# A change to a kernel

A Trainium2 kernel in raw Bass. Each change is traced through the code before it is run; then its result is given, and at the end why.

## The inputs

From the reference program:

~~~python
kernel_name = 'mk_gnn_resnorm_d4_gnn_r32_0ad430'
~~~

The reference program's inputs, by name, type and shape:

~~~text
x: float32 [3125, 128]
src: int32 [53125]
dst: int32 [53125]
edge_attr_20: float32 [53125, 20]
edge_attr_64: float32 [53125, 64]
edge_weight: float32 [53125]
L0_gnn_eps: float32 [4]
L0_gnn_W1: float32 [4, 32, 128]
L0_gnn_b1: float32 [4, 32]
L0_gnn_g1: float32 [4, 32]
L0_gnn_bt1: float32 [4, 32]
L0_gnn_W2: float32 [4, 32, 32]
L0_gnn_b2: float32 [4, 32]
L0_gnn_g2: float32 [4, 32]
L0_gnn_bt2: float32 [4, 32]
L0_gnn_W3: float32 [4, 128, 32]
L0_gnn_b3: float32 [4, 128]
L1_gnn_W1: float32 [128, 320]
L1_gnn_b1: float32 [128]
L1_gnn_W2: float32 [128, 128]
L1_gnn_b2: float32 [128]
L1_gnn_U1: float32 [128, 256]
L1_gnn_c1: float32 [128]
L1_gnn_U2: float32 [128, 128]
L1_gnn_c2: float32 [128]
L2_gnn_W1: float32 [3, 128, 256]
L2_gnn_W2: float32 [3, 256, 128]
L2_gnn_gamma: float32 [3, 256]
L2_gnn_beta: float32 [3, 256]
L2_gnn_t: float32 [3]
L3_gnn_W_in: float32 [128, 128]
L3_gnn_b_in: float32 [128]
L3_gnn_W_f: float32 [128, 20]
L3_gnn_b_f: float32 [128]
L3_gnn_W_out: float32 [128, 128]
L3_gnn_b_out: float32 [128]
~~~

## The kernel

This version passes the check below. Parts that the changes do not touch are left out, as marked.

~~~python
import numpy as np
import concourse.bass as bass
import concourse.mybir as mybir
from contextlib import ExitStack
F32, BF16, F16 = mybir.dt.float32, mybir.dt.bfloat16, mybir.dt.float16
I32, I16 = mybir.dt.int32, mybir.dt.int16
ALU = mybir.AluOpType
ACT = mybir.ActivationFunctionType
AX = mybir.AxisListType
N = 3125
E = 53125
D = 128
# ... lines 13 to 28 left out
PIECES = [(j, j * PW, min(PW, N - j * PW)) for j in range((N + PW - 1) // PW)]
# ... lines 30 to 32 left out
GL, GH = 4, 32
FE, FR = 64, 20
ROW = 24
ONE_C, RCUT_C, DST_C, SRC_C = 20, 21, 22, 23
AL, AH = 3, 256
# ... lines 38 to 43 left out
EW, PAIR = 128, 2
PAIRS = -(-E // (PAIR * EW))
TP = PAIRS // 2
MW = 64
MT = -(-N // MW)
VISITS = PAIRS + MT - 1
KB, RING, LAG = 3, 4, 2
EDGE_VISITS, SLOTS, DEPTH = PAIRS + NT - 1, 8, 4
assert PAIRS == 2 * TP and VISITS == 256 and EDGE_VISITS % 8 == 0 and N - (MT - 1) * MW < MW
RW = 6
class Steps:
    def __init__(self, eng, sem, base=0, apart=False):
        self.eng, self.sem, self.base, self.n, self.apart = eng, sem, base, 0, apart
# ... lines 57 to 71 left out
def build(nc, a, out):
    ctx = ExitStack()
    with ctx, nc.allow_non_contiguous_dma(reason="small columns"):
        used, held = {}, []
        def sem(name):
            used[name] = used.get(name, 0) + 1
            held.append(nc.alloc_semaphore(f"{name}_{used[name]}"))
            return held[-1]
# ... lines 80 to 86 left out
        work = ctx.enter_context(nc.sbuf_tensor("work", [128, 4 * N], F32))
# ... lines 88 to 91 left out
        ps = ctx.enter_context(nc.psum_tensor("ps", [128, 8, 512], F32))
        T = [work[:, k * N:(k + 1) * N] for k in range(4)]
# ... lines 94 to 99 left out
        x_kept = nc.dram_tensor("x_kept", (D, N), F32, kind="Internal").ap()
# ... lines 101 to 122 left out
def prepare(G, keep):
    nc, a, sem, work, ranges, ident, ps = (G[k] for k in ("nc", "a", "sem", "work", "ranges", "ident", "ps"))
# ... lines 125 to 148 left out
    before, rest = w_(P, P, BF16), w_(P, P, BF16)
    ident16 = ident[:, :].bitcast(BF16).rearrange("p (c t) -> p c t", t=2)[0:CR, 0:CR, 1]
    s_rows, s_load, s_const, s_v = sem("rows_loaded"), sem("sources_loaded"), sem("constants_ready"), sem("vector_step")
# ... lines 152 to 158 left out
    with nc.Block() as block:
        @block.sync
        def _(eng):
            eng.dma_start(dst_i, a["dst"].rearrange("(r c) -> r c", r=CR)).then_inc(s_rows, 16)
            eng.dma_start(src_i, a["src"].rearrange("(r c) -> r c", r=CR)).then_inc(s_rows, 16)
# ... lines 164 to 168 left out
        def _(eng):
            imprecise = dict(allow_small_or_imprecise_dtypes=True)
            step = Steps(eng, s_p)
            for out, size in ((lo, 0), (up, 1)):
                eng.iota(out, pattern=[[WN, NW]], base=WN * size, channel_multiplier=0,
                         **imprecise).then_inc(s_const, 1)
            eng.iota(chunk_id, pattern=[[1, CJ]], base=1, channel_multiplier=CJ, **imprecise).then_inc(s_const, 1)
            eng.iota(bin_id, pattern=[[1, NB]], base=0, channel_multiplier=0, **imprecise).then_inc(s_const, 1)
            eng.iota(base_w, pattern=[[WBASE, NW]], base=0, channel_multiplier=0, **imprecise).then_inc(s_const, 1)
            eng.iota(win_id, pattern=[[1, NW + 1]], base=0, channel_multiplier=0, **imprecise).then_inc(s_const, 1)
            eng.memset(ident[:, :], 0.0)
            eng.memset(rest, 1.0).then_inc(s_const, 1)
            step(eng.memset(before, 1.0))
            eng.affine_select(out=ident[:, :], in_=ident[:, :], compare_op=ALU.not_equal, fill=1.0, base=0,
                              pattern=[[-1, 128]], channel_multiplier=1).then_inc(s_const, 1)
            eng.affine_select(out=before, in_=before, compare_op=ALU.is_gt, fill=0.0, base=0,
                              pattern=[[1, P]], channel_multiplier=-1)
            eng.affine_select(out=rest, in_=rest, compare_op=ALU.is_ge, fill=0.0, base=0,
                              pattern=[[-1, P]], channel_multiplier=1).then_inc(s_const, 1)
# ... lines 188 to 199 left out
        def _(eng):
            for b, h in MOVES:
                eng.wait_ge(s_moved, h + 1)
                eng.activation(low_v[:, h * HALF:(h + 1) * HALF], ps[0:P, b + 2, 0:HALF], ACT.Copy).then_inc(s_out, 1)
            eng.activation(low_c[:, 0:NC].rearrange("p (r j) -> p r j", j=CJ),
                           ps[0:P, 1, 0:NC].rearrange("p (j r) -> p r j", j=CJ), ACT.Copy).then_inc(s_out, 1)
            with eng.Fori(0, NB // 2) as i:
                for k in range(2):
                    eng.wait_ge(s_rank, i * 2 + k + 1)
                    eng.activation(earlier[k][:, 0:NC], ps[0:P, 2 * k, 0:NC], ACT.Copy).then_inc(s_early, 1)
        @block.tensor
        def _(eng):
            eng.wait_ge(s_const, 9)
# ... lines 213 to 220 left out
            for b, h in MOVES:
                for j in range(CJ):
                    at = (CJ - 1 - j) * NW + h * HALF
                    for part, bank in ((win16, b), (code16, b), (low16, b + 2)):
                        ins = eng.matmul(ps[0:P, bank, 0:HALF], part[:, j * P:(j + 1) * P], pick[:, at:at + HALF],
                                         start=j == 0 and part is not code16,
                                         stop=j == CJ - 1 and part is not win16, skip_group_check=True)
# ... lines 228 to 236 left out
        def _(eng):
# ... lines 238 to 241 left out
            eng.wait_ge(s_rows, 32)
# ... lines 243 to 247 left out
            eng.wait_ge(s_const, 9)
            step(eng.tensor_scalar(chunk_rev, chunk_id, -1.0, float(NC + 1), ALU.mult, ALU.add))
            h3, g3 = (x[:, 0:NKEY * CJ].rearrange("p (w j) -> p w j", j=CJ) for x in (hit, hit2))
            lo3, up3 = (x.unsqueeze(2).to_broadcast([CR, NKEY, CJ]) for x in (lo, up))
            mn3, mx3 = (cmm[:, k * CJ:(k + 1) * CJ].unsqueeze(1).to_broadcast([CR, NKEY, CJ]) for k in (0, 1))
            id3, rv3 = (x.unsqueeze(1).to_broadcast([CR, NKEY, CJ]) for x in (chunk_id, chunk_rev))
# ... lines 254 to 282 left out
            step(eng.tensor_tensor(g3, chunk_id.unsqueeze(2).to_broadcast([CR, CJ, NW]),
                                   reach.unsqueeze(1).to_broadcast([CR, CJ, NW]), ALU.is_gt))
            step(eng.tensor_reduce(of_win, g3, axis=AX.X, op=ALU.add))
            step(eng.tensor_tensor(gx, win_id.unsqueeze(1).to_broadcast([CR, CJ, NW + 1]),
                                   of_win.unsqueeze(2).to_broadcast([CR, CJ, NW + 1]), ALU.is_equal))
            step(eng.tensor_tensor(hx, gx, ahead.unsqueeze(1).to_broadcast([CR, CJ, NW + 1]), ALU.mult))
# ... lines 289 to 301 left out
            for b, h in MOVES:
                eng.tensor_tensor(key_v[:, h * HALF:(h + 1) * HALF].rearrange("p (v w) -> p v w", w=NW),
                                  ps[0:P, b, 0:HALF].rearrange("p (v w) -> p v w", w=NW),
                                  base_w.unsqueeze(1).to_broadcast([P, F // 2, NW]), ALU.subtract)
# ... lines 306 to 337 left out
def adjacency(G, keep):
    nc, sem, work, ps, adj_all, adj, places, over_d = (
        G[k] for k in ("nc", "sem", "work", "ps", "adj_all", "adj", "places", "over_d"))
# ... lines 341 to 348 left out
    s_const, s_code, s_used, s_kept = sem("constants_ready"), sem("hots_ready"), sem("hots_used"), sem("window_kept")
# ... lines 350 to 360 left out
    with nc.Block() as block:
# ... lines 362 to 367 left out
        def _(eng):
            imprecise = dict(allow_small_or_imprecise_dtypes=True)
            eng.iota(code, pattern=[[1, WCOLS]], base=0, channel_multiplier=0, **imprecise).then_inc(s_const, 1)
            eng.iota(base_w, pattern=[[WBASE, NW]], base=0, channel_multiplier=0, **imprecise).then_inc(s_const, 1)
            eng.memset(adj_all[:, NT * N:NT * N + WN - 5], 0.0).then_inc(s_const, 1)
            eng.iota(low_iota, pattern=[[1, P]], base=0, channel_multiplier=0, **imprecise).then_inc(s_const, 1)
        @block.vector
        def _(eng):
            eng.wait_ge(s_const, 4)
            def body(g, parity, n):
                for k in range(n):
                    eng.wait_ge(s_used, g * GV + k * F + F)
                    at = low3[:, :, bass.ds(g * WG + k, 1)]
                    eng.tensor_tensor(lows[k].rearrange("p (v c) -> p v c", c=P),
                                      low_iota.unsqueeze(1).to_broadcast([P, F, P]), at.to_broadcast([P, F, P]),
# ... lines 383 to 387 left out
            eng.wait_ge(s_kept, NW + 2 * WG)
# ... lines 389 to 406 left out
        def _(eng):
            for _ in range(2 * WG):
                eng.nop(nofuse=True).then_inc(s_kept, 1)
            def body(g, parity, n):
                for k in range(n):
# ... lines 412 to 415 left out
                    eng.activation(out, ps[0:P, parity * WG + k, 0:WCOLS].rearrange("p (s c) -> p s c", c=WN)[:, :, 0:cols],
                                   ACT.Copy).then_inc(s_kept, 1)
            groups(eng, body)
        @block.tensor
        def _(eng):
            for _ in range(GV):
                eng.nop(nofuse=True).then_inc(s_used, 1)
            def body(g, parity, n):
                for k in range(n):
                    eng.wait_ge(s_kept, g * WG + k + 1)
# ... lines 426 to 435 left out
def gin(G):
    nc, a, sem, small, ident, ps, adj, T = (G[k] for k in ("nc", "a", "sem", "small", "ident", "ps", "adj", "T"))
    s_ = Words(small)
    w1, w2, w3 = s_(D, GL * GH), s_(GH, GL * GH), s_(GH, GL * D)
# ... lines 440 to 450 left out
    X, S, zb, h = T[1], T[2], T[3][0:GH, :], T[2][0:GH, :]
# ... lines 452 to 460 left out
    with nc.Block() as block:
        @block.sync
        def _(eng):
            for dst, src in ((T[0], a["x"]), (w1, a["gin_w1"]), (w2, a["gin_w2"]), (w3, a["gin_w3"]),
                             (b3, a["gin_b3"]),
                             (eps, a["gin_eps"].rearrange("(o l) -> o l", o=1).to_broadcast([D, GL]))):
                eng.dma_start(dst, src).then_inc(s_load, 16)
            for i, name in enumerate(("b1", "g1", "bt1", "b2", "g2", "bt2")):
                eng.dma_start(vec[:, i * GL:(i + 1) * GL], a["gin_" + name]).then_inc(s_load, 16)
        @block.vector
        def _(eng):
# ... lines 472 to 484 left out
            with eng.Fori(0, GL) as l:
# ... lines 486 to 488 left out
                eng.tensor_copy(w1l, w1[:, bass.ds(l * GH, GH)])
                eng.tensor_scalar(w1e, w1[:, bass.ds(l * GH, GH)], eps[:, bass.ds(l, 1)], None, ALU.mult)
                eng.tensor_copy(w2l, w2[:, bass.ds(l * GH, GH)])
# ... lines 492 to 524 left out
        def _(eng):
            eng.wait_ge(s_load, 192)
            for j in ACT_P:
                _, c0, cw = PIECES[j]
                eng.activation(X[:, c0:c0 + cw], T[0][:, c0:c0 + cw], ACT.Copy).then_inc(s_xa, 1)
            with eng.Fori(0, GL) as l:
                for b, s0, s1 in halves:
                    eng.wait_ge(s_y, l * 2 + b + 1)
                    eng.activation(parts[:, s0:s1, 0:GH],
                                   ps[0:P, b, 0:(s1 - s0) * GH].rearrange("p (s c) -> p s c", c=GH),
                                   ACT.Copy).then_inc(s_hi, 1)
                for j in ACT_P:
                    _, c0, cw = PIECES[j]
                    eng.wait_ge(s_sum, l * NP + j + 1)
                    eng.activation(S[0:YW - 1, c0:c0 + cw], ps[0:YW - 1, j, 0:cw], ACT.Copy).then_inc(s_sa, 1)
# ... lines 540 to 555 left out
        def _(eng):
            eng.wait_ge(s_merge, 1)
            with eng.Fori(0, GL) as l:
# ... lines 559 to 567 left out
                def tile(s, start, last):
                    for j, c0, cw in PIECES:
# ... lines 570 to 574 left out
                        ins = eng.matmul(ps[0:YW - 1, j, 0:cw], w, m, start=start, stop=last, skip_group_check=True)
# ... lines 576 to 595 left out
def mlp_first(G):
    a, small = G["a"], G["small"]
    s_ = Words(small, PAIR * PAIRS)
    hot_all = s_(EW, 2 * PAIR * MW)
    s_(TP, VISITS)
    done = s_(1, PAIRS, I32)
    last = s_(TP, 2, I32)
    wa, wb = hot_all[:, 0:D], hot_all[:, D:2 * D]
    e3 = a["dst_all"][0:PAIR * EW * PAIRS].rearrange("(g e) -> g e", e=PAIR * EW)[:, PAIR * EW - 1:PAIR * EW]
    loads = ((wa, a["mlp_w1a"]), (wb, a["mlp_w1b"]), (last, e3.rearrange("(p j) e -> p (j e)", j=2)),
             (done, e3.rearrange("g e -> e g")))
    return dict(hot_all=hot_all, done=done, last=last, wa=wa, wb=wb, loads=loads, at=s_.at)
def layernorm(G, save_degree=False, fetch=None, early=None):
    nc, sem, small, ident, ps, T, deg_row = (G[k] for k in ("nc", "sem", "small", "ident", "ps", "T", "deg_row"))
# ... lines 610 to 613 left out
    s_const, s_z, s_mean, s_d, s_sq = (sem(n) for n in ("constants_ready", "residual_added", "mean_ready",
                                                        "centred", "squared"))
    s_var, s_sd, s_inv, s_spread, s_deg = (sem(n) for n in ("variance_ready", "deviation_ready", "inverted",
# ... lines 617 to 619 left out
    with nc.Block() as block:
        @block.sync
        def _(eng):
            if early:
                for dst, src in early["loads"]:
                    eng.dma_start(dst, src).then_inc(s_early, 16)
                eng.wait_ge(s_early, 16 * len(early["loads"]))
            if save_degree:
                eng.dma_start(deg_row[:, :], T[2][3 * GH:3 * GH + 1, :]).then_inc(s_deg, 16)
                eng.wait_ge(s_deg, 16)
# ... lines 630 to 633 left out
        def _(eng):
            eng.memset(epsc, EPS_LN)
            eng.memset(ones, 1.0 / D).then_inc(s_const, 1)
            for j, c0, cw in PIECES:
                eng.tensor_tensor(z[:, c0:c0 + cw], T[0][:, c0:c0 + cw], z[:, c0:c0 + cw], ALU.add).then_inc(s_z, 1)
            if save_degree:
                eng.wait_ge(s_deg, 16)
# ... lines 641 to 645 left out
            for g, tiles in groups:
                c0, c1 = tiles[0] * P, (tiles[-1] + 1) * P
                eng.wait_ge(s_spread, g + 1)
                eng.tensor_tensor(T[0][:, c0:c1], d[:, c0:c1], ps[:, g, 0:c1 - c0], ALU.mult)
        @block.tensor
        def _(eng):
            eng.wait_ge(s_const, 1)
# ... lines 653 to 661 left out
            for g, tiles in groups:
                for i, s in enumerate(tiles):
                    ins = eng.matmul(ps[:, g, i * P:(i + 1) * P], inv[:, s:s + 1].to_broadcast([P, D]),
# ... lines 665 to 667 left out
        def _(eng):
# ... lines 669 to 673 left out
            eng.wait_ge(s_const, 1)
            eng.wait_ge(s_var, 1)
            eng.activation(inv, ps[0:P, 7, 0:NT], ACT.Sqrt, bias=epsc[0:P, :]).then_inc(s_sd, 1)
def edge_mlp(G, first):
    nc, a, sem, work, small, ident, ps, T, p_rows, deg_row, x_kept, pay = (
        G[k] for k in ("nc", "a", "sem", "work", "small", "ident", "ps", "T", "p_rows", "deg_row", "x_kept", "pay"))
    x = T[0]
    groups = [(g, range(4 * g, min(NT, 4 * g + 4))) for g in reversed(range((NT + 3) // 4))]
    quads = [(g, range(4 * g, min(MT, 4 * g + 4))) for g in reversed(range((MT + 3) // 4))]
    NGR, NQ = len(groups), len(quads)
# ... lines 684 to 688 left out
    node, iota = l_(MW, 1), l_(EW, MW)
    QW_AT, R_AT = 4 * N - MT * MW - MT * D, 4 * N - MT * MW
    assert l_.at <= QW_AT
    qw = work[:, QW_AT:R_AT]
    qw3 = qw.rearrange("p (w c) -> p w c", c=D)
    R = work[:, R_AT:4 * N]
    stage = {g: work[0:P, R_AT + 512 * g:R_AT + 512 * g + len(t) * D] for g, t in groups[1:]}
    stage[NGR - 1] = pay[0:P, 0:D]
    HELD = 8
    h_ = Words(work, QW_AT + 2 * D, QW_AT + HELD * D)
# ... lines 699 to 701 left out
    hot_all, done, last, wa, wb = (first[k] for k in ("hot_all", "done", "last", "wa", "wb"))
    hot = [hot_all[:, b * PAIR * MW:(b + 1) * PAIR * MW] for b in range(2)]
    b1 = hot_all[0:MW, 0:D]
    iota_v = Words(small, PAIR * PAIRS + 2 * PAIR * MW)(TP, VISITS)
    visit = iota_v[0:1, :].bitcast(I32)
    done_f = done.bitcast(F32)
# ... lines 708 to 712 left out
    SUM = [ps[:, 4 + b, 0:MW] for b in range(2)]
    PASSED = ps[0:EW, 3, 0:VISITS]
    s_b1, s_kept, s_src, s_dst = (sem(n) for n in ("bias_loaded", "x_kept", "sources_loaded", "targets_loaded"))
    s_const, s_place, s_qw, s_w1e, s_late = (sem(n) for n in (
        "constants_ready", "places_ready", "tile_cleared", "w1e_loaded", "late_w1e_loaded"))
    s_rows, s_p, s_prow, s_qrow, s_q = (sem(n) for n in (
        "p_product", "p_read_out", "p_rows_written", "q_product", "q_read_out"))
    s_t, s_pass, s_count, s_tab, s_f, s_clear = (sem(n) for n in (
        "table_step", "passed_ready", "passed_counted", "visits_ready", "targets_ready", "sums_cleared"))
    s_km = [sem(f"edges_loaded_{b}") for b in range(KB)]
    s_g = [sem(f"rows_gathered_{b}") for b in range(RING)]
    s_ht, s_prod, s_gd, s_add, s_relu, s_hot, s_tot, s_r = (sem(n) for n in (
        "hots_by_node", "preactivation", "groups_gathered", "rows_added", "relu_ready", "hots_by_edge", "pair_summed",
# ... lines 726 to 739 stand in the diff
        at = visit[0:1, max(v, 0):min(v + n, VISITS)]
        _, words = nc.values_load_multi_w_load_instructions(
            at, engines=[eng.engine], min_val=0, max_val=(MT - 1) * 512 + PAIR * (PAIRS - 1),
            skip_runtime_bounds_check_because="each word is made of a pair below PAIRS and a tile below the tile count")
        return dict(zip(range(max(v, 0), min(v + n, VISITS)), words))
    WITHIN = "both parts of a visit's word are bounded by the way the table is made"
    def column_of(word):
        return nc.s_assert_within(word & 511, 0, PAIR * (PAIRS - 1), skip_runtime_bounds_check_because=WITHIN)
    def slot_of(word, slots):
        return nc.s_assert_within(word & (PAIR * (slots - 1)), 0, PAIR * (slots - 1),
                                  skip_runtime_bounds_check_because=WITHIN)
    def tile_of(word):
        return nc.s_assert_within(word >> 9, 0, MT - 1, skip_runtime_bounds_check_because=WITHIN)
# ... lines 753 to 755 left out
        eng.dma_start(p_rows.rearrange("(s p) c -> p s c", p=P)[:, tiles[0]:tiles[-1] + 1, :],
                      stage[g].rearrange("p (s c) -> p s c", c=D)).then_inc(s_prow, 16)
    with nc.Block() as block:
        @block.sync
        def _(eng):
            eng.dma_start(src_i, a["src_all"]).then_inc(s_src, 16)
            for n in range(0, NGR, 2):
                rows_out(eng, n)
# ... lines 764 to 772 stand in the diff
                    words = visits_of(eng, v, 8)
                c, b = column_of(words[v]), v % KB
                if v >= KB:
                    eng.wait_ge(s_prod, v - KB + 1)
                eng.dma_start(kmat[b][0:MW, :].bitcast(I32),
                              a["dst_all"].rearrange("(o e) -> o e", o=1)[:, bass.ds(c * EW, PAIR * EW)]
                              .to_broadcast([MW, PAIR * EW])).then_inc(s_km[b], 16)
                eng.dma_start(kmat[b][MW:128, :],
                              a["edge_attr_64"][:, bass.ds(c * EW, PAIR * EW)]).then_inc(s_km[b], 16)
            eng.wait_ge(s_gd, PAIRS)
            for dst, src in ((w2, a["mlp_w2"]), (u1b, a["mlp_u1b"]), (u1a, a["mlp_u1a"])):
# ... lines 784 to 790 stand in the diff
            eng.wait_ge(s_prod, VISITS)
            eng.dma_start(deg, deg_row).then_inc(s_deg, 16)
            eng.wait_ge(s_r, VISITS)
            eng.dma_start(x, x_kept[:, :]).then_inc(s_back, 16)
        @block.gpsimd
        def _(eng):
            imprecise = dict(allow_small_or_imprecise_dtypes=True)
            eng.iota(group_id, pattern=[[1, 2]], base=0, channel_multiplier=2, **imprecise).then_inc(s_const, 1)
# ... lines 799 to 804 stand in the diff
            eng.iota(iota, pattern=[[1, MW]], base=0, channel_multiplier=0, **imprecise).then_inc(s_place, 1)
            eng.iota(tile_v, pattern=[[1, VISITS]], base=0, channel_multiplier=0, **imprecise).then_inc(s_place, 1)
            eng.wait_ge(s_src, 16)
            eng.wait_ge(s_tab, 1)
            eng.wait_ge(s_prow, 16 * NGR)
            for g in range(PAIRS + LAG):
                if g < PAIRS:
                    if g >= RING:
                        n = eng.value_load(done[0:1, g - RING:g - RING + 1], min_val=1, max_val=VISITS)
# ... lines 814 to 825 left out
        def _(eng):
            step = Steps(eng, s_t)
            def tiles_of(out):
                step(eng.tensor_scalar(out, out, 1.0 / MW, 0.5 / MW - 0.5, ALU.mult, ALU.add))
                step(eng.tensor_scalar(out, out, MAGIC, -MAGIC, ALU.add, ALU.add))
            eng.wait_ge(s_const, 3)
# ... lines 832 to 838 left out
            step(eng.tensor_copy(done_f, done))
            tiles_of(done_f)
            step(eng.scalar_tensor_tensor(done_f, iota_v[0:1, 0:PAIRS], 1.0, done_f, ALU.add, ALU.add))
            step(eng.tensor_copy(done, done_f))
            eng.wait_ge(s_count, 1)
# ... lines 844 to 846 left out
            eng.wait_ge(s_b1, 16)
            eng.wait_ge(s_qw, 1)
            for n, (g, tiles) in enumerate(quads):
                w0, n_w, tall = tiles[0], len(tiles), min(MW, N - tiles[0] * MW)
                eng.wait_ge(s_qrow, n + 1)
                if w0 == 0:
                    eng.wait_ge(s_kept, 16)
                eng.tensor_tensor(qw3[0:tall, w0:w0 + n_w, :],
                                  ps[0:tall, 4 + g % 4, 0:n_w * D].rearrange("p (s c) -> p s c", c=D),
                                  b1[0:tall, :].unsqueeze(1).to_broadcast([tall, n_w, D]), ALU.add).then_inc(s_q, 1)
            eng.wait_ge(s_dst, 16)
            eng.tensor_copy(dst_f, dst_f.bitcast(I32)).then_inc(s_f, 1)
            eng.wait_ge(s_prow, 16 * NGR)
            eng.memset(R, 0.0).then_inc(s_clear, 1)
# ... lines 861 to 864 left out
            step(eng.tensor_scalar(tile_v, tile_v, float(MW), None, ALU.mult))
            eng.nop(nofuse=True).then_inc(s_tab, 1)
            eng.wait_ge(s_clear, 1)
            def by_node(v):
                b = v % KB
                eng.wait_ge(s_km[b], 32 * (v // KB + 1))
                eng.tensor_scalar(kmat[b][0:MW, :], kmat[b][0:MW, :].bitcast(I32), node[:, 0:1], tile_v[0:MW, v:v + 1],
                                  ALU.subtract, ALU.is_equal).then_inc(s_ht, 1)
            def by_edge(v, word):
# ... lines 874 to 876 left out
                for k in range(PAIR):
                    ins = eng.tensor_scalar(hot[v % 2][:, k * MW:(k + 1) * MW], iota, tile_v[:, v:v + 1],
# ... lines 879 to 889 left out
            def collect(v, word):
# ... lines 891 to 893 left out
                r = R[:, bass.ds(tile_of(word) * MW, MW)]
# ... lines 895 to 898 left out
            for v in range(VISITS):
                if v % 8 == 6 and v + 2 < VISITS:
                    words = {k: words[k] for k in words if k >= v - 1}
                    words.update(visits_of(eng, v + 2, 8))
                if v + 1 < VISITS:
                    by_node(v + 1)
                add(v, words[v])
                if v:
                    collect(v - 1, words[v - 1])
                if v + 1 < VISITS:
# ... lines 909 to 933 stand in the diff
        @block.tensor
        def _(eng):
            for n, (g, tiles) in enumerate(groups):
                if n >= 4:
                    eng.wait_ge(s_p, n - 3)
                for i, s in enumerate(tiles):
                    ins = eng.matmul(ps[0:P, g % 4, i * D:(i + 1) * D], x[:, s * P:(s + 1) * P], wa, start=True, stop=True)
                ins.then_inc(s_rows, 1)
            for n, (g, tiles) in enumerate(quads):
                if n >= 4:
                    eng.wait_ge(s_q, n - 3)
                if n == 3:
                    eng.wait_ge(s_p, NGR)
                    eng.wait_ge(s_pass, 1)
                    for j in range(2):
                        tall = TP - j
                        ins = eng.matmul(PASSED, one16[0:tall, :], passed[0:tall, j * VISITS:(j + 1) * VISITS],
                                         start=j == 0, stop=j == 1)
                    ins.then_inc(s_count, 1)
                for i, w in enumerate(tiles):
                    tall = min(MW, N - w * MW)
                    ins = eng.matmul(ps[0:tall, 4 + g % 4, i * D:(i + 1) * D], x[:, w * MW:w * MW + tall], wb,
                                     start=True, stop=True)
# ... lines 957 to 963 stand in the diff
                b, w = v % KB, tile_of(word)
                eng.wait_ge(s_ht, v + 1)
                if v >= 2:
                    eng.wait_ge(s_add, v - 1)
                for k in range(PAIR):
                    ins = eng.matmul(PROD[v % 2][:, k * D:(k + 1) * D], kmat[b][:, k * EW:(k + 1) * EW],
                                     qw[:, bass.ds(w * D, D)], start=True, stop=True)
                ins.then_inc(s_prod, 1)
            def total(v):
# ... lines 973 to 976 left out
                for k in range(PAIR):
                    ins = eng.matmul(SUM[v % 2], rows[v % 2][:, k * D:(k + 1) * D], hot[v % 2][:, k * MW:(k + 1) * MW],
                                     start=k == 0, stop=k == PAIR - 1)
                ins.then_inc(s_tot, 1)
            words = visits_of(eng, 0, 8)
            products(0, words[0])
            for v in range(VISITS):
                if v % 8 == 7 and v + 1 < VISITS:
                    words = visits_of(eng, v + 1, 8)
                if v + 1 < VISITS:
# ... lines 987 to 1005 stand in the diff
def genconv(G):
    nc, a, sem, small, ranges, ident, ps, adj, T, x_kept = (
        G[k] for k in ("nc", "a", "sem", "small", "ranges", "ident", "ps", "adj", "T", "x_kept"))
    pay, places, edge_rows = G["pay"], G["places"], G["edge_rows"]
    acc, x, z, den = T
    h1 = [T[2], T[3]]
    w2 = T[0][:, 0:2 * D].rearrange("p (k c) -> p k c", k=2)
    s_ = Words(small)
# ... lines 1014 to 1016 left out
    w1 = s_(D, AH)
# ... lines 1018 to 1020 left out
    ext, lim, spread, top = s_(D, 2), s_(D, 2), s_(D, 1), s_(D, 1)
# ... lines 1022 to 1033 left out
    s_z, s_e, s_m, s_f = sem("exponents_ready"), sem("exp_ready"), sem("message_ready"), sem("weighted_ready")
# ... lines 1035 to 1043 left out
    s_x, s_xa, s_xv, s_fin, s_back = (sem(n) for n in ("x_product", "x_by_scalar", "x_by_vector", "weights_free",
# ... lines 1045 to 1057 left out
    with nc.Block() as block:
        @block.sync
        def _(eng):
            eng.dma_start(t_all, a["agg_t"].rearrange("(o l) -> o l", o=1).to_broadcast([D, AL])).then_inc(s_t, 16)
# ... lines 1062 to 1082 left out
            eng.dma_start(T[0], x_kept[:, :]).then_inc(s_back, 16)
            eng.wait_ge(s_back, 16)
        @block.gpsimd
        def _(eng):
# ... lines 1087 to 1092 left out
            with eng.Fori(0, AL) as l:
                eng.wait_ge(s_spread, l + 1)
                eng.nop(nofuse=True)
                eng.partition_all_reduce(top, spread, D, bass.bass_isa.ReduceOp.max).then_inc(s_top, 1)
# ... lines 1097 to 1108 left out
        def _(eng):
# ... lines 1110 to 1123 left out
            with eng.Fori(0, AL) as l:
# ... lines 1125 to 1134 left out
                step(eng.tensor_tensor(spread, lim[:, 0:1], lim[:, 1:2], ALU.subtract))
                step(eng.tensor_scalar(spread, spread, BAND - REACH, 1.0 / BAND, ALU.add, ALU.mult))
                eng.tensor_scalar(spread, spread, 0.0, float(1 << 19), ALU.max, ALU.min).then_inc(s_spread, 1)
# ... lines 1138 to 1149 left out
                with eng.Fori(0, count) as b:
# ... lines 1151 to 1153 left out
                    def exponents(c0, c1):
                        zc = z[:, c0:c1]
                        zs(eng.tensor_scalar(zc, x[:, c0:c1], 0.0, t_l, ALU.max, ALU.mult))
                        eng.tensor_scalar(zc, zc, shift_z, 0.0, ALU.add, ALU.min).then_inc(s_z, 1)
                    exponents(0, 2 * P)
                    def message(s, k):
                        n, nf = r * (2 * NT) + NT + s, r * NT + s
                        eng.wait_ge(s_f, nf + 1)
                        eng.tensor_scalar(m, tile_cols(x, s), 0.0, EPS_MSG, ALU.max, ALU.add).then_inc(s_m, 1)
                        eng.wait_ge(s_m, nf + 1)
# ... lines 1164 to 1238 left out
        def _(eng):
            with eng.Fori(0, AL) as l:
                eng.wait_ge(s_fin, l + 1)
                eng.dma_start(w1, a["agg_w1"][:, bass.ds(l * AH, AH)]).then_inc(s_w1, 16)
# ... lines 1243 to 1246 left out
                with eng.Fori(0, count) as b:
# ... lines 1248 to 1253 left out
                    def high(q, s, k, first):
# ... lines 1255 to 1260 left out
                        eng.activation(parts[k][:, 0:D], MISC, ACT.Copy).then_inc(s_hi, 1)
                    for q in range(2):
# ... lines 1263 to 1269 left out
                        if q == 0:
                            for j in ACT_P:
                                _, c0, cw = PIECES[j]
                                eng.wait_ge(s_sum, r * (2 * NP) + j + 2)
                                eng.activation(den[:, c0:c0 + cw], ps[:, j, 0:cw], ACT.Copy).then_inc(s_dena, 1)
                eng.wait_ge(s_h, (l + 1) * NP)
                eng.dma_start(w2, a["agg_w2"][:, bass.ds(l * 2, 2), :]).then_inc(s_w2, 16)
                for k in range(2):
                    for j, c0, cw in PIECES:
                        eng.wait_ge(s_h1, l * (2 * NP) + k * NP + j + 1)
                        eng.activation(h1[k][:, c0:c0 + cw], ps[:, j, 0:cw], ACT.Copy).then_inc(s_h1o, 1)
# ... lines 1281 to 1293 left out
        def _(eng):
# ... lines 1295 to 1297 left out
            with eng.Fori(0, AL) as l:
# ... lines 1299 to 1304 left out
                with eng.Fori(0, count) as b:
                    r = before + b
                    for q in range(2):
# ... lines 1308 to 1312 left out
                        def products(s, k, first, last):
                            n = r * (2 * NT) + q * NT + s
                            eng.wait_ge(s_parts, n + 2)
                            for i in range(3):
                                for j, c0, cw in PIECES:
# ... lines 1318 to 1328 left out
                                    ins = eng.matmul(ps[:, j, 0:cw], parts[k][:, i * D:(i + 1) * D], cols,
                                                     start=first and i == 0, stop=last and i == 2,
                                                     skip_group_check=True)
# ... lines 1332 to 1341 left out
                for k in range(2):
                    for j, c0, cw in PIECES:
# ... lines 1344 to 1349 left out
                        eng.matmul(ps[:, j, 0:cw], w1[:, k * D:(k + 1) * D], x[:, c0:c0 + cw],
                                   start=True, stop=True).then_inc(s_h1, 1)
                eng.wait_ge(s_w2, l * 16 + 16)
                for j, c0, cw in PIECES:
                    eng.wait_ge(s_r1, l * (2 * NP) + 2 * j + 2)
                    eng.matmul(ps[:, j, 0:cw], w2[:, 0, :], h1[0][:, c0:c0 + cw], start=True, stop=False)
                    eng.matmul(ps[:, j, 0:cw], w2[:, 1, :], h1[1][:, c0:c0 + cw], start=False,
# ... lines 1357 to 1360 left out
def interaction_store(G):
    free = Words(G["adj_words"])
    rows_t = free(EW, PAIR * PAIRS * ROW)
    last, done = free(TP, 2, I32), free(1, PAIRS, I32)
    w_in, b_in, w_out, b_out = free(D, D), free(EW, D), free(D, D), free(D, 1)
    return dict(free=free, rows_t=rows_t, last=last, done=done, w_in=w_in, b_in=b_in, w_out=w_out, b_out=b_out)
def fetch_rows(G, store, eng, queue, signal):
    a, edge_rows = G["a"], G["edge_rows"]
    er = edge_rows.rearrange("(p c) f -> p (c f)", p=EW)
    half = PAIR * PAIRS * ROW // 2
    if queue == 0:
        ends = edge_rows.rearrange("(p g k) f -> p g k f", g=PAIRS, k=PAIR)[EW - 1, :, PAIR - 1, SRC_C:SRC_C + 1].bitcast(I32)
        eng.dma_start(store["w_in"], a["int_w_in"]).then_inc(signal, 16)
        eng.dma_start(store["b_in"], a["int_b_in"].rearrange("(o c) -> o c", o=1).to_broadcast([EW, D])).then_inc(signal, 16)
        eng.dma_start(store["last"], ends.rearrange("(p j) o -> p (j o)", j=2)).then_inc(signal, 16)
        eng.dma_start(store["done"], ends.rearrange("g o -> o g")).then_inc(signal, 16)
        eng.dma_start(store["w_out"], a["int_w_out"]).then_inc(signal, 16)
        eng.dma_start(store["b_out"], a["int_b_out"].rearrange("(c o) -> c o", o=1)).then_inc(signal, 16)
    at = queue * half
    eng.dma_start(store["rows_t"][:, at:at + half], er[:, at:at + half]).then_inc(signal, 16)
def interaction(G, store):
    nc, a, sem, work, small, ident, ps, T = (
        G[k] for k in ("nc", "a", "sem", "work", "small", "ident", "ps", "T"))
    h_rows = G["h_rows"]
    x, S = T[0], T[2]
    free, rows_t, last, done, w_in, b_in, w_out, b_out = (store[k] for k in (
        "free", "rows_t", "last", "done", "w_in", "b_in", "w_out", "b_out"))
    row3 = rows_t.rearrange("p (c f) -> p c f", f=ROW)
    row3_i = rows_t.bitcast(I32).rearrange("p (c f) -> p c f", f=ROW)
    last_f, done_f = last.bitcast(F32), done.bitcast(F32)
    groups = [(g, range(4 * g, min(NT, 4 * g + 4))) for g in range((NT + 3) // 4)]
    NGR = len(groups)
# ... lines 1393 to 1401 left out
    half = s_(D, 1)
# ... lines 1403 to 1406 left out
    s_const, s_wz, s_load, s_half = sem("constants_ready"), sem("weights_zeroed"), sem("weights_loaded"), sem("half_ready")
    s_rows, s_h, s_hrow = sem("rows_ready"), sem("h_read_out"), sem("h_rows_written")
    s_t, s_pass, s_count, s_tab, s_clear, s_one = (sem(n) for n in (
# ... lines 1410 to 1430 left out
    with nc.Block() as block:
        @block.sync
        def _(eng):
# ... lines 1434 to 1438 left out
            eng.wait_ge(s_hrow, 16 * NGR)
# ... lines 1440 to 1449 left out
        def _(eng):
            imprecise = dict(allow_small_or_imprecise_dtypes=True)
            eng.iota(group_id, pattern=[[1, 2]], base=0, channel_multiplier=2, **imprecise).then_inc(s_const, 1)
            eng.iota(iota_v, pattern=[[1, EDGE_VISITS]], base=0, channel_multiplier=0, **imprecise).then_inc(s_const, 1)
            eng.memset(one16, 1.0).then_inc(s_const, 1)
            eng.memset(w_f, 0.0).then_inc(s_wz, 1)
            eng.iota(tile_v, pattern=[[1, EDGE_VISITS]], base=0, channel_multiplier=0, **imprecise).then_inc(s_const, 1)
            eng.iota(iota, pattern=[[1, P]], base=0, channel_multiplier=0, **imprecise).then_inc(s_const, 1)
            eng.memset(S, 0.0).then_inc(s_clear, 1)
            eng.wait_ge(s_tab, 1)
            eng.wait_ge(s_hrow, 16 * NGR)
            for g in range(PAIRS + LAG):
                if g < PAIRS:
                    if g >= SLOTS:
                        n = eng.value_load(done[0:1, g - SLOTS:g - SLOTS + 1], min_val=1, max_val=EDGE_VISITS)
# ... lines 1465 to 1476 left out
        def _(eng):
# ... lines 1478 to 1481 left out
            eng.memset(half, 0.5).then_inc(s_half, 1)
            for g, tiles in groups:
                n = len(tiles)
                eng.wait_ge(s_rows, g + 1)
                eng.tensor_tensor(stage[g][:, 0:n * D].rearrange("p (s c) -> p s c", c=D),
                                  ps[0:P, g % 4, 0:n * D].rearrange("p (s c) -> p s c", c=D),
                                  b_in[0:P, :].unsqueeze(1).to_broadcast([P, n, D]), ALU.add).then_inc(s_h, 1)
            eng.wait_ge(s_const, 5)
# ... lines 1490 to 1496 left out
            step(eng.tensor_copy(done_f, done))
            tiles_of(done_f)
            step(eng.scalar_tensor_tensor(done_f, iota_v[0:1, 0:PAIRS], 1.0, done_f, ALU.add, ALU.add))
            step(eng.tensor_copy(done, done_f))
            eng.wait_ge(s_count, 1)
# ... lines 1502 to 1539 left out
            for v in range(EDGE_VISITS):
                if v % 8 == 0:
                    words = {k: words[k] for k in words if k >= v - 2}
                    words.update(visits_of(eng, v, 8))
# ... lines 1544 to 1550 left out
        def _(eng):
# ... lines 1552 to 1564 left out
            def attributes(v):
# ... lines 1566 to 1568 left out
                eng.activation(attr_t[v % DEPTH], TR[v % 2], ACT.Copy).then_inc(s_at, 1)
            def logs(v):
# ... lines 1571 to 1578 left out
                eng.activation(soft[b], soft[b], ACT.Ln, bias=half[0:EW, :], scale=0.5).then_inc(s_ln, 1)
# ... lines 1580 to 1588 left out
        def _(eng):
            for g, tiles in groups:
# ... lines 1591 to 1595 left out
                ins.then_inc(s_rows, 1)
# ... lines 1597 to 1601 left out
            ins.then_inc(s_count, 1)
            eng.wait_ge(s_h, NGR)
# ... lines 1604 to 1636 left out
    s_o, s_e, s_m, s_l, s_b = (sem(n) for n in ("output_product", "exp_ready", "product_bounded", "log_ready",
                                                "bias_ready"))
    b_low, e = s_(D, 1), T[1]
    with nc.Block() as block:
# ... lines 1641 to 1645 left out
        def _(eng):
            for j, c0, cw in PIECES:
                eng.wait_ge(s_m, j + 1)
                eng.activation(e[:, c0:c0 + cw], e[:, c0:c0 + cw], ACT.Exp).then_inc(s_e, 1)
            for j, c0, cw in PIECES:
                eng.wait_ge(s_e, j + 1)
                eng.activation(e[:, c0:c0 + cw], e[:, c0:c0 + cw], ACT.Ln, bias=half, scale=0.5).then_inc(s_l, 1)
        @block.vector
        def _(eng):
            eng.tensor_scalar(b_low, b_out, -LOG2, None, ALU.add).then_inc(s_b, 1)
            for j, c0, cw in PIECES:
                eng.wait_ge(s_o, j + 1)
                eng.tensor_scalar(e[:, c0:c0 + cw], ps[:, j, 0:cw], b_out, A_MAX, ALU.add, ALU.min).then_inc(s_m, 1)
# ... lines 1659 to 1664 left out
    nc, sem, T, out = G["nc"], G["sem"], G["T"], G["out"]
# ... lines 1666 to 1671 left out
def layout(inputs):
# ... lines 1673 to 1676 left out
    src_all = np.concatenate([i["src"], np.zeros(over, np.int32)]).astype(np.int32)
    dst_all = np.concatenate([i["dst"], np.full(over, N, np.int32)]).astype(np.int32)
    bits = lambda v: v.astype(np.int32, copy=False).view(np.float32)[:, None]
    w = i["edge_weight"][:, None]
    pay = np.concatenate([i["edge_attr_20"], np.zeros_like(w), w, bits(i["dst"]), bits(i["src"])], axis=1)
    r = dict(x=i["x"].T, src=i["src"], dst=i["dst"], src_cols=cols(i["src"]), dst_cols=cols(i["dst"]),
             src_all=src_all.reshape(-1, EW).T, dst_cols_all=dst_all.reshape(-1, EW).T, dst_all=dst_all,
             edge_pay=pay, edge_attr_64=spare(i["edge_attr_64"].T),
             gin_w1=i["L0_gnn_W1"].transpose(2, 0, 1).reshape(D, GL * GH),
             gin_w2=i["L0_gnn_W2"].transpose(2, 0, 1).reshape(GH, GL * GH),
             gin_w3=i["L0_gnn_W3"].transpose(2, 0, 1).reshape(GH, GL * D),
             gin_b3=i["L0_gnn_b3"].T, gin_eps=i["L0_gnn_eps"])
    for n in ("b1", "g1", "bt1", "b2", "g2", "bt2"):
# ... lines 1690 to 1696 stand in the diff
             agg_w2=i["L2_gnn_W2"].reshape(AL * 2, D, D).transpose(1, 0, 2),
             agg_vec=gb.transpose(3, 0, 1, 2).reshape(D, AL * 4), agg_t=i["L2_gnn_t"])
    r.update(int_w_in=i["L3_gnn_W_in"].T, int_b_in=i["L3_gnn_b_in"], int_w_f=i["L3_gnn_W_f"].T,
             int_b_f=i["L3_gnn_b_f"], int_w_out=i["L3_gnn_W_out"].T, int_b_out=i["L3_gnn_b_out"])
    return {k: np.ascontiguousarray(v) for k, v in r.items()}
def kernel(**inputs):
    import concourse.bacc as bacc
    from concourse.bass_utils import run_bass_kernel_spmd as run
    nc = bacc.Bacc("TRN2", target_bir_lowering=False, num_devices=1)
# ... lines 1706 to 1712 left out
~~~

## The check

Each version is built for the chip and then run in the instruction-level simulator with its race detector on. The run must end, and the outputs must be finite and agree with the reference within bounds. A version can fail by a data race, a semaphore race, a deadlock, NaN or inf, wrong values, a read of memory that it has not written, or a refusal by the build. The simulator fills memory that was never written with NaN and refuses most reads of bytes that still belong to an earlier tile.

## Change 1, to the kernel above

~~~diff
--- before.py
+++ after.py
@@ -726,14 +726,16 @@
         "tile_added"))
     n_ = Words(small)
     w2, u1a, u1b = (n_(D, D) for _ in range(3))
+    w2u = w2
     n_ = Words(small, EW * 5 + 32, EW * 5 + 32 + VISITS)
-    u2, c1, c2 = n_(D, D), n_(D, 1), n_(D, 1)
-    b2 = done.bitcast(F32)[0:1, 0:D]
+    u2, c1, c2, b2 = n_(D, D), n_(D, 1), n_(D, 1), n_(D, 1)
+    b2u = done.bitcast(F32)[0:1, 0:D]
+    FOLD, FOLD_B = ps[:, 7, 0:D], ps[0:1, 7, D:2 * D]
     assert PAIR * PAIRS + 2 * PAIR * MW == EW * 5 + 32 and PAIRS >= D
-    deg, agg, update = T[1][0:1, :], T[1], T[1]
-    s_late_w, s_late_u, s_deg, s_back, s_m, s_mo = (sem(n) for n in (
-        "message_weights_loaded", "update_weights_loaded", "degree_loaded", "x_back", "messages_ready",
-        "messages_read_out"))
+    deg, update = T[1][0:1, :], T[1]
+    s_late_w, s_late_u, s_deg, s_back, s_fold, s_folded = (sem(n) for n in (
+        "message_weights_loaded", "update_weights_loaded", "degree_loaded", "x_back", "weights_joined",
+        "joined_read_out"))
     s_u, s_uo, s_o = sem("hidden_ready"), sem("hidden_read_out"), sem("update_ready")
     READ = VISITS - 4
     def visits_of(eng, v, n):
@@ -764,9 +766,6 @@
             eng.wait_ge(s_qrow, NQ)
             eng.wait_ge(s_kept, 16)
             eng.dma_start(dst_f.bitcast(I32), a["dst_cols_all"]).then_inc(s_dst, 16)
-            eng.wait_ge(s_count, 1)
-            eng.dma_start(qw3[FE:128, 0:HELD, :],
-                          a["mlp_w1e"].unsqueeze(1).to_broadcast([FE, HELD, D])).then_inc(s_late, 16)
             eng.wait_ge(s_tab, 1)
             for v in range(VISITS):
                 if v % 8 == 0:
@@ -784,7 +783,7 @@
                 eng.dma_start(dst, src).then_inc(s_late_w, 16)
             eng.wait_ge(s_r, READ)
             eng.wait_ge(s_tot, READ)
-            for dst, src in ((u2, a["mlp_u2"]), (b2, a["mlp_b2"].rearrange("(o c) -> o c", o=1)),
+            for dst, src in ((u2, a["mlp_u2"]), (b2, a["mlp_b2"].rearrange("(c o) -> c o", o=1)),
                              (c1, a["mlp_c1"].rearrange("(c o) -> c o", o=1)),
                              (c2, a["mlp_c2"].rearrange("(c o) -> c o", o=1))):
                 eng.dma_start(dst, src).then_inc(s_late_u, 16)
@@ -799,6 +798,22 @@
             eng.iota(iota_v, pattern=[[1, VISITS]], base=0, channel_multiplier=0, **imprecise).then_inc(s_const, 1)
             eng.memset(one16, 1.0).then_inc(s_const, 1)
             eng.memset(qw3[0:MW, MT - 1, :], 0.0).then_inc(s_qw, 1)
+            def spread(w0, w1):
+                eng.tensor_copy(qw3[FE:128, w0:w1, :],
+                                qw3[FE:128, HELD:HELD + 1, :].to_broadcast([FE, w1 - w0, D])).then_inc(s_late, 1)
+            half = (HELD + 1 + MT) // 2
+            eng.wait_ge(s_const, 3)
+            eng.wait_ge(s_qw, 1)
+            eng.wait_ge(s_w1e, 16)
+            spread(HELD + 1, half)
+            eng.wait_ge(s_rows, NGR)
+            eng.dma_start(b1, a["mlp_b1"].rearrange("(o c) -> o c", o=1).to_broadcast([MW, D])).then_inc(s_b1, 16)
+            eng.wait_ge(s_late, 1)
+            spread(half, MT)
+            eng.wait_ge(s_count, 1)
+            eng.wait_ge(s_late, 2)
+            spread(0, HELD)
+            eng.wait_ge(s_late, 3)
             eng.wait_ge(s_qrow, NQ)
             eng.wait_ge(s_kept, 16)
             eng.iota(node, pattern=[[0, 1]], base=0, channel_multiplier=1, **imprecise).then_inc(s_place, 1)
@@ -909,25 +924,23 @@
                     by_edge(v + 1, words[v + 1])
             collect(VISITS - 1, words[VISITS - 1])
             for j, c0, cw in PIECES:
-                eng.wait_ge(s_m, j + 1)
-                eng.tensor_copy(agg[:, c0:c0 + cw], ps[:, j, 0:cw]).then_inc(s_mo, 1)
-            for j, c0, cw in PIECES:
                 eng.wait_ge(s_o, j + 1)
                 eng.tensor_scalar(update[:, c0:c0 + cw], ps[:, j, 0:cw], c2, None, ALU.add)
         @block.scalar
         def _(eng):
+            eng.dma_start(qw3[FE:128, HELD, :], a["mlp_w1e"]).then_inc(s_w1e, 16)
             for n, (g, tiles) in enumerate(groups):
                 eng.wait_ge(s_rows, n + 1)
                 eng.activation(stage[g], ps[0:P, g % 4, 0:len(tiles) * D], ACT.Copy).then_inc(s_p, 1)
                 if n % 2 == 1:
                     rows_out(eng, n)
-            eng.dma_start(b1, a["mlp_b1"].rearrange("(o c) -> o c", o=1).to_broadcast([MW, D])).then_inc(s_b1, 16)
             eng.dma_start(x_kept[:, :], x).then_inc(s_kept, 16)
-            eng.dma_start(qw3[FE:128, HELD:MT, :],
-                          a["mlp_w1e"].unsqueeze(1).to_broadcast([FE, MT - HELD, D])).then_inc(s_w1e, 16)
             for v in range(VISITS):
                 eng.wait_ge(s_add, v + 1)
                 eng.activation(rows[v % 2], rows[v % 2], ACT.Relu).then_inc(s_relu, 1)
+            eng.wait_ge(s_fold, 2)
+            eng.activation(w2u, FOLD, ACT.Copy).then_inc(s_folded, 1)
+            eng.activation(b2u, FOLD_B, ACT.Copy).then_inc(s_folded, 1)
             for j, c0, cw in PIECES:
                 eng.wait_ge(s_u, j + 1)
                 eng.activation(R[:, c0:c0 + cw], ps[:, j, 0:cw], ACT.Relu, bias=c1).then_inc(s_uo, 1)
@@ -957,7 +970,7 @@
                 ins.then_inc(s_qrow, 1)
             eng.wait_ge(s_q, NQ)
             eng.wait_ge(s_w1e, 16)
-            eng.wait_ge(s_late, 16)
+            eng.wait_ge(s_late, 3)
             eng.wait_ge(s_tab, 1)
             eng.nop(nofuse=True)
             def products(v, word):
@@ -987,19 +1000,20 @@
                     products(v + 1, words[v + 1])
                 total(v)
             eng.wait_ge(s_late_w, 48)
+            eng.wait_ge(s_late_u, 64)
+            eng.matmul(FOLD, w2, u1b, start=True, stop=True).then_inc(s_fold, 1)
+            eng.matmul(FOLD_B, b2, u1b, start=True, stop=True).then_inc(s_fold, 1)
             eng.wait_ge(s_r, VISITS)
+            eng.wait_ge(s_folded, 2)
             for j, c0, cw in PIECES:
-                eng.matmul(ps[:, j, 0:cw], w2, R[:, c0:c0 + cw], start=True, stop=False, skip_group_check=True)
-            eng.wait_ge(s_late_u, 64)
+                eng.matmul(ps[:, j, 0:cw], w2u, R[:, c0:c0 + cw], start=True, stop=False, skip_group_check=True)
             eng.wait_ge(s_deg, 16)
             for j, c0, cw in PIECES:
-                eng.matmul(ps[:, j, 0:cw], b2, deg[:, c0:c0 + cw], start=False, stop=True,
-                           skip_group_check=True).then_inc(s_m, 1)
+                eng.matmul(ps[:, j, 0:cw], b2u, deg[:, c0:c0 + cw], start=False, stop=False, skip_group_check=True)
             eng.wait_ge(s_back, 16)
             for j, c0, cw in PIECES:
-                eng.wait_ge(s_mo, j + 1)
-                eng.matmul(ps[:, j, 0:cw], u1b, agg[:, c0:c0 + cw], start=True, stop=False)
-                eng.matmul(ps[:, j, 0:cw], u1a, x[:, c0:c0 + cw], start=False, stop=True).then_inc(s_u, 1)
+                eng.matmul(ps[:, j, 0:cw], u1a, x[:, c0:c0 + cw], start=False, stop=True,
+                           skip_group_check=True).then_inc(s_u, 1)
             for j, c0, cw in PIECES:
                 eng.wait_ge(s_uo, j + 1)
                 eng.matmul(ps[:, j, 0:cw], u2, R[:, c0:c0 + cw], start=True, stop=True).then_inc(s_o, 1)
@@ -1690,7 +1704,7 @@
         r["gin_" + n] = i["L0_gnn_" + n].T
     w1, u1 = i["L1_gnn_W1"].T, i["L1_gnn_U1"].T
     r.update(mlp_w1a=w1[:D], mlp_w1b=w1[D:2 * D], mlp_w1e=w1[2 * D:], mlp_b1=i["L1_gnn_b1"],
-             mlp_w2=i["L1_gnn_W2"].T, mlp_b2=i["L1_gnn_b2"], mlp_u1a=u1[:D], mlp_u1b=u1[D:],
+             mlp_w2=i["L1_gnn_W2"], mlp_b2=i["L1_gnn_b2"], mlp_u1a=u1[:D], mlp_u1b=u1[D:],
              mlp_c1=i["L1_gnn_c1"], mlp_u2=i["L1_gnn_U2"].T, mlp_c2=i["L1_gnn_c2"])
     gb = np.stack([i["L2_gnn_gamma"].reshape(AL, 2, D), i["L2_gnn_beta"].reshape(AL, 2, D)], axis=1)
     r.update(agg_w1=i["L2_gnn_W1"].transpose(1, 0, 2).reshape(D, AL * AH),
~~~

### Trace

1. Hunks in the diff's order.
- Names: `w2u` aliases `w2`; `b2` becomes a column of `small`; `b2u` is the `done` words; `FOLD` and `FOLD_B` lie in PSUM bank 7; `agg`, `s_m`, `s_mo` go; `s_fold`, `s_folded` come.
- Sync: the broadcast DMA of `mlp_w1e` into `qw3[FE:128, 0:HELD, :]` goes; `b2` loads as a column.
- GpSimd: three `spread` copies within `qw3[FE:128]` count `s_late` 1 to 3; the `b1` DMA moves here.
- Vector: the `agg` read-out goes.
- Scalar: one-tile load of `mlp_w1e` at the block's start; its `b1` and broadcast DMAs go; two fold read-outs come.
- Tensor: waits `s_late` 3; two fold matmuls; one accumulation over `w2u`, `b2u`, `u1a`.
- Layout: `mlp_w2` is no longer transposed.

2. Addresses. MT = ceil(3125/64) = 49. `QW_AT = 4 * N - MT * MW - MT * D` = 12500 - 3136 - 6272 = 3092. `R_AT` = 9364. `x = T[0]` is work columns 0 to 3124. So tile 0 of `qw3`, columns 3092 to 3219, shares 33 columns (3092 to 3124) with x. Tile 8 is at 4116 to 4243; the `h_` words lie from 3348 to 4115, tiles 2 to 7.

3. The first load, `eng.dma_start(qw3[FE:128, HELD, :], a["mlp_w1e"])`, writes columns 4116 to 4243, clear of x, `h_` and `stage` (at 9364 and up). GpSimd waits `s_w1e` 16 before copying from it. With HELD = 8, `half` = (8+1+49)//2 = 29. The copies cover tiles 9 to 28, 29 to 48 and 0 to 7, and with tile 8 loaded all 49 are written. `memset(qw3[0:MW, MT - 1, :])` and Vector's sums write partitions 0 to 63, the copies 64 to 127. Both operands are in SBUF, which GpSimd may reach.

4. The `b1` DMA writes over `wa`, and also needs its readers finished. GpSimd waits `s_rows` NGR, raised by the last `wa` matmul; matmuls complete in program order. `b1` covers columns 0 to 127 only, and `wb` begins at D. This closes. A possible cycle: Vector waits `s_b1`; GpSimd needs `s_rows` for it, which needs `s_p` from Scalar, which waits for nothing of GpSimd. No cycle.

5. The third copy, `spread(0, HELD)`, takes over for the removed sync DMA. That DMA followed `eng.wait_ge(s_qrow, NQ)`, `eng.wait_ge(s_kept, 16)` and `eng.wait_ge(s_count, 1)` on the sync queue. On GpSimd, the waits before the copy are `s_const` 3, `s_qw` 1, `s_w1e` 16, `s_rows` NGR, `s_late` 1, `s_count` 1 and `s_late` 2. `s_qrow` and `s_kept` are waited for only after the copy. Who still reads columns 3092 to 3124 on partitions 64 to 127 at that time?

6. Tensor readers first. In the reversed quads, tile 48 is the only one that reaches those columns: x columns 3072 to 3124, at n = 0. `s_count` is raised at n == 3, later in TensorE's program order. So that read is over once `s_count` is 1. The reads under `groups` are over by `s_rows` NGR. The missing `s_qrow` wait therefore harms nothing here.

7. The DMA reader is `eng.dma_start(x_kept[:, :], x).then_inc(s_kept, 16)`. Scalar issues it after all its read-outs. It reads all 128 partitions of columns 0 to 3124, so the 33 shared ones are among them. Does `s_count` 1 imply its completion? `s_count` follows `s_p` NGR and `s_pass` 1. `s_p` NGR rises when Scalar's last activation ends, before or at the issue of the x_kept DMA. `s_pass` comes from Vector's table work, partly in lines left out, over the `last` words, `iota_v` and `passed`. The printed Vector code has its own `if w0 == 0: eng.wait_ge(s_kept, 16)` much later, for this same shared tile, which would be idle if `s_kept` had been awaited already.

8. Could another awaited count carry the DMA's completion? `s_w1e` is an earlier DMA from the same Scalar queue, and its completion says nothing of a later one. `s_b1` is not awaited by GpSimd. The Trainium skill's page on DMA states that the full increment is the ordering an author has. Nothing printed makes `s_kept` 16 precede the copy. The copy's write to work[64:128, 3092:3125] and the x_kept read are unordered.

9. Consequence in values: x_kept could store `mlp_w1e` weights as x for 33 nodes, which the reload `eng.dma_start(x, x_kept[:, :])` would bring back. The overlap is reported as a race first, whether or not the values come out wrong.

10. The fold. `mlp_w2` is now [out, in], so `matmul(FOLD, w2, u1b)` gives W2ᵀ·u1b, indexed [in, hidden], which `w2u` needs as lhsT. `b2` [D,1] gives a [1, D] row at `FOLD_B`. Each is one closed group, so the second `start` clearing bank 7's bits loses no data. Scalar waits `s_fold` 2, so Tensor is not in that bank then. `w2u` overwrites `w2` after its reader.

11. Space for the update words: u2, c1, c2, b2 take 131 of 256 words. They load after `s_r` and `s_tot` reach READ = 252; the last visit words are fetched at indices 248 to 255, beyond 131. `b2u` covers 128 of `done`, long read by then, since 252 visits need nearly all gathers issued.

12. The single accumulation starts with `w2u`, adds `b2u` and `u1a`, and signals `s_u` on the last. `s_folded` 2, `s_deg` 16 and `s_back` 16 precede the operands. `update` in T[1] is written only after `s_o`, past the last use of `deg`. PW and the PROD banks are not printed.

13. Weighing: the fold holds in the printed lines, and the replicated tiles are complete. The one fault is step 7: `spread(0, HELD)` moved ahead of the wait on `s_kept`, writing x's last 33 columns while the x_kept DMA may read them. The race detector is expected to report it, unless a left-out Vector line before `s_pass` waits for `s_kept`, which the later printed wait makes unlikely. Forecast: a data race.

Verdict before the run: it fails with a data race (chance of passing: 9 in 100).

### Result

The version failed with a data race.

~~~text
RaceCondition: Single-core race (core 0)
WRITE(work) without proper synchronization with prior op READ(work) that updates x_kept_1 to 16, but this WRITE only waited on x_kept_1 >= 0 since its last clear or decrement (652 increments before that are not counted). The prior op is SDMA packets on HWDGE queue of Activation (qActDynamicHW) engines 0,1,2,3,4,5,6,7,8,9,10,11,12,13,14,15 (#4 on engine 0).
Prior Instruction I-21997 : ACT DMACopy out=[dt.float32@x_kept_set:[[3125, 128], [1, 3125]]] in=[dt.float32@work_set:[[12500, 128], [1, 3125]]] queue=qActDynamicHW mode=Copy oob_is_err=True cce_op=AluOpType.bypass single_packet=False ant_dge_precooked=True  update:S[x_kept_1]+=16
Current Instruction I-4890 :  PL TensorCopy wait:S[late_w1e_loaded_1]>=2 out=[dt.float32@work_set+803092:[[12500, 64], [1, 1024]]] in=[dt.float32@work_set+804116:[[12500, 64], [0, 8], [1, 128]]]  update:S[late_w1e_loaded_1]++1
~~~

## Trying a fix

Step 7 found it: I-21997 is Scalar's `x_kept` DMA, I-4890 is `spread(0, HELD)`, and `x_kept_1 >= 0` means GpSimd had not awaited `s_kept`. The copy must wait for 16. Moving up both later waits also restores the removed DMA's `s_qrow` ordering.

~~~diff
--- before.py
+++ after.py
@@ -813,8 +813,8 @@
             eng.wait_ge(s_count, 1)
             eng.wait_ge(s_late, 2)
+            eng.wait_ge(s_qrow, NQ)
+            eng.wait_ge(s_kept, 16)
             spread(0, HELD)
             eng.wait_ge(s_late, 3)
-            eng.wait_ge(s_qrow, NQ)
-            eng.wait_ge(s_kept, 16)
             eng.iota(node, pattern=[[0, 1]], base=0, channel_multiplier=1, **imprecise).then_inc(s_place, 1)
             eng.iota(iota, pattern=[[1, MW]], base=0, channel_multiplier=0, **imprecise).then_inc(s_place, 1)
~~~

The copy now follows the full `s_kept` increment and `s_qrow` NQ, which also implies Vector's earlier quad sums. No cycle appears: `s_b1` and `s_qw` are supplied before these waits, and TensorE needs `s_late` 3 only after all quads. No count or space total changes. The remaining risk is a second fault in the fold, whose bank, word reuse and left-out lines the first race may have hidden. A pass is likely. Chance of passing: 86 in 100.

The patched version passed the check.

The pass confirms that the moved waits remove the reported race and that no second fault shows in the simulator; the patched version was not run on a chip. It cures the fault. The pair needs only `s_kept`; `s_qrow` was never tested apart, and NQ there implies nine of Vector's thirteen quad sums, not all. The third copy gives up its overlap with the last quads and the `x_kept` save.

## Why change 1 failed

The rule is that an engine's write over bytes that a DMA reads must be ordered after that read. The DMA's full completion increment gives that order, and the Trainium skill's DMA page names that semaphore as the ordering an author has. Here nothing that GpSimd awaited gave it, directly or through another engine. Before the change, sync's own `eng.wait_ge(s_kept, 16)` stood ahead of its write into these tiles. A chip is exposed too: the copy may put `mlp_w1e` values into columns not yet saved, and `eng.dma_start(x, x_kept[:, :])` would bring them back (not run).

The trace in hindsight. Steps 5, 7 and 8 decided it, and hold on the missing wait. The addresses recount, and tile 8 at 4116 is the copy's source, 804116 - 800000. `half` = 29, PAIRS = 208 and the 131 update words also hold, and quad n = 0 does read x columns 3072 to 3124.

Step 7's "before or at the issue of the x_kept DMA" has no printed line that ties that issue to the activation's end; the verdict does not need it. Step 3 puts all of `stage` at 9364 and up, but `stage[NGR - 1]` is `pay[0:P, 0:D]`, whose place is not printed; the race does not turn on it. Steps 7 and 13 left open a hidden `s_kept` wait behind `s_pass`; the message's ">= 0" closes that. Step 12 left PW and the PROD banks open; the patched version keeps that code and passed.

To carry over. When a write is moved from a DMA on one queue to another engine, list every wait that stood ahead of it on the old queue, and check that each reader and each earlier writer of the overlapped bytes, a DMA included, is still ordered before the new write.
